# A change to a kernel

A Trainium2 kernel in raw Bass. Each change is traced through the code before it is run; then its result is given, and at the end why.

## The inputs

From the reference program:

~~~python
kernel_name = 'mk_seq_postln_d1_jaxref_r4_c0add1'
_drawn_inputs = setup_inputs
def setup_inputs(seed: int=0):
    np.random.seed(seed)
    _w = jnp.asarray
    def _L0_attn_setup():
        import jax, jax.numpy as jnp
        import numpy as np
        HIDDEN = 256
        STATE = 16
        BATCH = 4
        SEQ = 1024
        LN_EPS = 1e-05
        key = jax.random.key(seed)
        k_x, k_a, k_b, k_c, k_d = jax.random.split(key, 5)
        x = jax.random.normal(k_x, (BATCH, SEQ, HIDDEN), dtype=jnp.float32)
        A = jax.random.normal(k_a, (STATE, STATE), dtype=jnp.float32) * 0.1
        B = jax.random.normal(k_b, (STATE, HIDDEN), dtype=jnp.float32) * 0.1
        C = jax.random.normal(k_c, (HIDDEN, STATE), dtype=jnp.float32) * 0.1
        D = jax.random.normal(k_d, (HIDDEN, HIDDEN), dtype=jnp.float32) * 0.1
        gamma = jnp.ones((HIDDEN,), dtype=jnp.float32)
        beta = jnp.zeros((HIDDEN,), dtype=jnp.float32)
        return {'x': x, 'A': A, 'B': B, 'C': C, 'D': D, 'gamma': gamma, 'beta': beta}
    _L0_attn_in = _L0_attn_setup()
    def _L0_ffn_setup():
        import jax, jax.numpy as jnp
        import numpy as np
        BLOCK = 16
        _GRID = jnp.array([0.0, 0.5, 1.0, 1.5, 2.0, 3.0, 4.0, 6.0], dtype=jnp.float32)
        _MID = jnp.array([0.25, 0.75, 1.25, 1.75, 2.5, 3.5, 5.0], dtype=jnp.float32)
        def fp4_quant_dequant(x):
            shape = x.shape
            xb = x.reshape(shape[:-1] + (shape[-1] // BLOCK, BLOCK))
            scale = jnp.max(jnp.abs(xb), axis=-1, keepdims=True) / 6.0
            scale = jnp.maximum(scale, jnp.float32(1e-12))
            xn = xb / scale
            idx = jnp.searchsorted(_MID, jnp.abs(xn))
            q = _GRID[idx] * jnp.sign(xn) * scale
            return q.reshape(shape)
        def fp4_linear(x, w):
            xq = fp4_quant_dequant(x)
            wq = fp4_quant_dequant(w)
            return jnp.einsum('bsk,nk->bsn', xq, wq)
        key = jax.random.key(seed)
        k1, k2, k3, k4 = jax.random.split(key, 4)
        H, I = (256, 704)
        x = jax.random.normal(k1, (4, 1024, H), dtype=jnp.float32)
        w_gate = jax.random.normal(k2, (I, H), dtype=jnp.float32) * 0.02
        w_up = jax.random.normal(k3, (I, H), dtype=jnp.float32) * 0.02
        w_down = jax.random.normal(k4, (H, I), dtype=jnp.float32) * 0.02
        return {'x': x, 'w_gate': w_gate, 'w_up': w_up, 'w_down': w_down}
    _L0_ffn_in = _L0_ffn_setup()
    _d = {'L0_attn_x': _L0_attn_in['x'], 'L0_attn_A': _L0_attn_in['A'], 'L0_attn_B': _L0_attn_in['B'], 'L0_attn_C': _L0_attn_in['C'], 'L0_attn_D': _L0_attn_in['D'], 'L0_attn_gamma': _L0_attn_in['gamma'], 'L0_attn_beta': _L0_attn_in['beta'], 'L0_ffn_w_gate': _L0_ffn_in['w_gate'], 'L0_ffn_w_up': _L0_ffn_in['w_up'], 'L0_ffn_w_down': _L0_ffn_in['w_down']}
    _x0 = _d['L0_attn_x']
    _d['L0_attn_x'] = jax.random.normal(jax.random.fold_in(jax.random.key(seed), 1), (4, 2048, 256), dtype=_x0.dtype)
    del _x0
    return _d
def setup_inputs(seed=0):
    import zlib
    import numpy as np
    out = dict(_drawn_inputs(seed))
    spreads = {'L0_attn_gamma': (1.0, 0.2), 'L0_attn_beta': (0.0, 0.1)}
    factors = {}
    for name, (base, spread) in spreads.items():
        noise = np.random.default_rng([zlib.crc32(name.encode()), seed]).standard_normal(out[name].shape)
        drawn = base * np.exp(spread * noise) if base else spread * noise
        out[name] = jnp.asarray(drawn.astype(out[name].dtype))
    for name, factor in factors.items():
        out[name] = (out[name] * factor).astype(out[name].dtype)
    return out
~~~

## The kernel

This version passes the check below. Parts that the changes do not touch are left out, as marked.

~~~python
from contextlib import ExitStack
import concourse.bass as bass
from concourse import mybir
F32 = mybir.dt.float32
F32R = mybir.dt.float32r
ALU = mybir.AluOpType
ACT = mybir.ActivationFunctionType
AX_X = mybir.AxisListType.X
P = 128
CHUNK = 8
SUPER = 8
BLOCK = 16
# ... lines 13 to 18 left out
def ssm_fp4_ffn(nc, x, A, B, C, D, gamma, beta, w_gate, w_up, w_down, out):
# ... lines 20 to 42 left out
    NKD = len(KD)
# ... lines 44 to 49 left out
    W_GROUPS = [(0, "gu", 0, 2), (1, "gu", 2, 2), (1, "gu", 4, 2), (2, "gu", 6, 2), (2, "gu", 8, 1),
                (3, "gu", 9, 2), (4, "dA", 0, 0), (4, "dB", 0, 0), (5, "dA", 1, 0), (5, "dB", 1, 0)]
# ... lines 52 to 58 left out
    with ExitStack() as ctx:
        def sb(name, shape, dt=F32):
            return ctx.enter_context(nc.sbuf_tensor(name, shape, dt))
        def bank(name):
            return ctx.enter_context(nc.psum_tensor(name, [P, 512], F32))
        def sem(name):
            return ctx.enter_context(nc.semaphore(name))
        ident = sb("ident", [P, P])
        neg_half = sb("neg_half", [P, 1])
        eps = sb("eps", [P, 1])
        unread = sb("unread", [P, 1])
# ... lines 70 to 84 left out
        bRaw = sb("bRaw", [N, H])
        csum = sb("csum", [P, 4])
        power = sb("power", [N, 2 * SQUARES, N])
        qRev = sb("qRev", [N, CHUNK + 1, N])
        gPair = sb("gPair", [P, KH, 3 * N])
        tMat = sb("tMat", [P, P])
        sRev = sb("sRev", [N, 2 * SUPER, N])
        fLast = sb("fLast", [N, CHUNKS])
        carry = sb("carry", [N, BATCH, SPB + 1])
        enter = sb("enter", [P, SUPERS])
        FREE = 2 * W_COLS
        scratch = sb("scratch", [P, FREE + 17 * H])
        wX = scratch[:, 0:W_COLS]
        wM = scratch[:, W_COLS:2 * W_COLS]
        wAm = sb("wAm", [P, 3, W_COLS // BLOCK])
        wTwice = sb("wTwice", [P, KH, P])
        def view(at, width, copies):
            assert at + width <= FREE + 17 * H
            part = scratch[:, at:at + width]
            return part if copies == 1 else part.rearrange("p (b k) -> p b k", b=copies)
        DOWN = WG_ROWS * H
        x1 = view(0, CHUNK * H, CHUNK)
        hAm = view(CHUNK * H, 4 * FB, 4)
        hSc = view(CHUNK * H + 4 * FB, 4 * FB, 4)
        hRc = view(CHUNK * H + 8 * FB, 4 * FB, 4)
        outTile = view(DOWN, RING * H, RING)
        hTail = view(DOWN + RING * H, 2 * P, 2)
        silu = view(W_COLS, 2 * FF, 2)
        hx = view(W_COLS + 2 * FF, 2 * FF, 2)
        hq = view(W_COLS + DOWN, 2 * FF, 2)
        xTile = view(FREE, RING * H, RING)
        xb = view(FREE + 4 * H, RING * H, RING)
        x1p = view(FREE + 8 * H, RING * H, RING)
        xq = view(FREE + 12 * H, 2 * H, 2)
        xm = view(FREE + 14 * H, 2 * H, 2)
        junk = view(FREE + 16 * H, H, 1)
        assert CHUNK * H + 12 * FB <= DOWN and 4 * FF <= DOWN
        xtHi = sb("xtHi", [P, 2, KH, P], F32R)
        xtLo = sb("xtLo", [P, 2, KH, P], F32R)
        htHi = sb("htHi", [P, 2, NKD, P], F32R)
        htLo = sb("htLo", [P, 2, NKD, P], F32R)
        xtTile = sb("xtTile", [P, RING, KH, P])
        stTile = sb("stTile", [P, RING, P], F32R)
        tHi = sb("tHi", [P, 2, KH, P], F32R)
        tLo = sb("tLo", [P, 2, KH, P], F32R)
        qPad = htHi[:, :, 0:SUPER // 2, :].bitcast(F32)
        cHi = xtHi[0:N, 0, :, :].rearrange("p c k -> p (c k)")
        cLo = xtLo[0:N, 0, :, :].rearrange("p c k -> p (c k)")
        nr2t = sb("nr2t", [P, CHUNK]); nr3t = sb("nr3t", [P, CHUNK])
        ms1 = sb("ms1", [P, CHUNK]); ve1t = sb("ve1t", [P, CHUNK]); rs1 = sb("rs1", [P, CHUNK])
        sum2 = sb("sum2", [P, CHUNK]); nm2t = sb("nm2t", [P, CHUNK]); ss2 = sb("ss2", [P, CHUNK])
        ve2t = sb("ve2t", [P, CHUNK]); rs2 = sb("rs2", [P, CHUNK])
        sum3 = sb("sum3", [P, CHUNK]); nm3t = sb("nm3t", [P, CHUNK]); ss3 = sb("ss3", [P, CHUNK])
        ve3t = sb("ve3t", [P, CHUNK]); rs3 = sb("rs3", [P, CHUNK])
        xAm = sb("xAm", [P, 4, HB]); xSc = sb("xSc", [P, 4, HB]); xRc = sb("xRc", [P, 4, HB])
        gu = ctx.enter_context(nc.psum_tensor("gu", [P, 3 * 512], F32))
        yb = bank("yb")
        turned = ctx.enter_context(nc.psum_tensor("turned", [P, 2 * 512], F32))
        grid = ctx.enter_context(nc.psum_tensor("grid", [P, 2 * 512], F32))
        GU_CUTS = [(0, 512), (512, 1024), (1024, GU)]
        amH = gu[:, GU:GU + FB]
        xt = turned[:, 0:H]
        ht = turned[:, H:H + NKD * P]
        db = turned[:, 512:512 + H]
        hm = grid[:, 0:FF]
        pwBank = gu[:, 0:512]
        gBank = [gu[:, 512:1024], grid[:, 0:512]]
        xtBank = [[yb[:, 0:512], gu[:, 1024:1536]], [grid[:, 0:512], gu[:, 1024:1536]]]
        dBank = turned[:, 512:1024]
        cBank = turned[:, 0:512]
        wbanks = [turned[:, 0:512], grid[:, 512:1024]]
        fBank = [gu[:, 512:1024], turned[:, 512:1024]]
        chainBank = [gu[:, 0:512], grid[:, 0:512]]
# ... lines 158 to 164 stand in the diff
        s_sums = sem("s_sums"); s_sumc = sem("s_sumc"); s_local = sem("s_local"); s_tDiag = sem("s_tDiag"); s_tMat = sem("s_tMat"); s_dc = sem("s_dc"); s_last = sem("s_last"); s_wzero = sem("s_wzero"); s_wtwice = sem("s_wtwice")
        s_link = [sem("s_link0"), sem("s_link1")]; s_linkc = [sem("s_linkc0"), sem("s_linkc1")]
        s_st_ps = sem("s_st_ps"); s_sthi = sem("s_sthi"); s_states = sem("s_states")
        s_wmax = sem("s_wmax"); s_wsum = sem("s_wsum"); s_wam = sem("s_wam"); s_wxn = sem("s_wxn"); s_wm = sem("s_wm"); s_wg = sem("s_wg")
        s_wq = sem("s_wq"); s_wt = sem("s_wt"); s_whi = sem("s_whi"); s_wlo = sem("s_wlo")
        s_ld = [sem(f"s_ld{r}") for r in range(RING)]
        s_ldt = [sem(f"s_ldt{r}") for r in range(RING)]
        s_ldx = [sem(f"s_ldx{r}") for r in range(RING)]
        s_st = [sem(f"s_st{r}") for r in range(RING)]
        s_thi = sem("s_thi"); s_tlo = sem("s_tlo")
        s_y = sem("s_y"); s_sq1 = sem("s_sq1"); s_ve1 = sem("s_ve1"); s_pow1 = sem("s_pow1")
        s_nr2 = sem("s_nr2"); s_nr3 = sem("s_nr3")
        s_u = sem("s_u"); s_xb = sem("s_xb"); s_x1p = sem("s_x1p")
        s_nm2 = sem("s_nm2"); s_sq2 = sem("s_sq2"); s_ve2 = sem("s_ve2"); s_pow2 = sem("s_pow2")
        s_x1 = sem("s_x1"); s_amx = sem("s_amx"); s_xnx = sem("s_xnx"); s_mx = sem("s_mx")
        s_gx = sem("s_gx"); s_qx = sem("s_qx"); s_tx = sem("s_tx"); s_xhi = sem("s_xhi"); s_xlo = sem("s_xlo")
        s_gate = sem("s_gate"); s_up = sem("s_up"); s_silu = sem("s_silu"); s_h = sem("s_h")
        s_hi = sem("s_hi"); s_lo = sem("s_lo"); s_t = sem("s_t")
        s_amh = sem("s_amh"); s_xnh = sem("s_xnh"); s_mh = sem("s_mh"); s_gh = sem("s_gh"); s_qh = sem("s_qh")
        s_dn = sem("s_dn")
        s_r = sem("s_r"); s_nm3 = sem("s_nm3"); s_sq3 = sem("s_sq3"); s_ve3 = sem("s_ve3")
        s_pow3 = sem("s_pow3"); s_out = sem("s_out")
        s_xam = sem("s_xam"); s_xsc = sem("s_xsc"); s_xsum = sem("s_xsum")
        s_ham = sem("s_ham"); s_hsc = sem("s_hsc"); s_hsum = sem("s_hsum")
        s_dve = sem("s_dve")
        dve_own = [0]
        x_v = x.rearrange("b (h p t) d -> (b h) p t d", p=P, t=CHUNK)
        out_v = out.rearrange("b (h p t) d -> (b h) p t d", p=P, t=CHUNK)
        def blocks(ap):
            return ap.rearrange("p (b k) -> p b k", k=BLOCK)
        def each_block(ap, n):
            return ap.unsqueeze(2).to_broadcast([P, n, BLOCK])
        PEELED = 2
        def copied(eng, u):
            eng.wait_ge(s_xtc, sum(k not in VECTOR_COPIES for k in range(u + 1)))
            if min(VECTOR_COPIES) <= u:
                eng.wait_ge(s_xtcv, sum(k in VECTOR_COPIES for k in range(u + 1)))
        def run(eng, ops, first):
            last = max(lag for _, lag in ops)
            def step(h, i, inside):
                for op, lag in ops:
                    if inside or 0 <= CHUNK * h + i - lag < TILES:
                        op(h, i - lag)
            for h in range(PEELED):
                for i in range(CHUNK):
                    if CHUNK * h + i >= first:
                        step(h, i, False)
            with eng.Fori(PEELED, HALVES) as h:
                for i in range(CHUNK):
                    step(h, i, True)
            for i in range(last):
                step(HALVES, i, False)
        def done(h, m):
            return h * CHUNK + (m + 1)
        def done_dma(h, m):
            return h * (16 * CHUNK // RING) + 16 * (m // RING + 1)
        def w_target(g, low):
            _, what, k, n = W_GROUPS[g]
            src = wbanks[g % 2]
            if what == "gu":
                dst = (wguLo if low else wguHi)[:, :, k * P:(k + n) * P].rearrange("p c (r k) -> p r c k", k=P)
                return dst, src[:, 0:n * KH * P].rearrange("p (r c k) -> p r c k", r=n, c=KH)
            first = 0 if what == "dA" else KDA
            return ((wdLo if low else wdHi)[:, first:first + KDA, k * P:(k + 1) * P],
                    src[:, 0:KDA * P].rearrange("p (c k) -> p c k", k=P))
        TAIL = 5
        def is_late(h, m):
            return isinstance(h, int) and h * CHUNK + m >= TILES - TAIL
        HALF = KDA * P
        SPLIT = 1
        def is_last(h, m):
            return isinstance(h, int) and h * CHUNK + m >= TILES - SPLIT
        def part(h, m, k):
# ... lines 238 to 254 left out
        def as_f32(ap):
            return ap.bitcast(F32)
# ... lines 257 to 264 left out
        def _(sp):
# ... lines 266 to 297 left out
            sp.wait_ge(s_pad, 1)
            for q, part_ in enumerate((cHi, cLo, cHi)):
                sp.dma_start(as_f32(cStack[N * q:N * q + N, :]), as_f32(part_)).then_inc(s_cstack, 16)
            load_x(4)
            load_x(5)
            sp.wait_ge(s_qpad0, 1)
            for c in range(SUPER):
                r = SUPER - 1 - c
                sp.dma_start(qPad[N * r:N * r + N, c // 4, c % 4, :],
                             qRev[:, 0:CHUNK, :].rearrange("p a n -> p (a n)")).then_inc(s_qpad, 16)
# ... lines 308 to 319 left out
            def load_states(h, m):
# ... lines 321 to 328 left out
                for q, part_ in enumerate((statesHi, statesHi, statesLo)):
                    if isinstance(tile, int) and tile == 0 and q % 2 == 0:
                        sp.wait_ge(s_states if q else s_sthi, 1)
                    sp.dma_start(as_f32(stTile[N * q:N * q + N, r, :]), as_f32(part_[rows, cols])).then_inc(s_ld[r], 16)
# ... lines 333 to 356 left out
        def _(pool):
            nc.gpsimd.memset(neg_half[:, :], -0.5).then_inc(s_half, 1)
            nc.gpsimd.memset(ident[:, :], 0.0).then_inc(s_const, 1)
# ... lines 360 to 363 left out
            pool.wait_ge(s_const, 1)
            nc.gpsimd.affine_select(out=ident[:, :], in_=ident[:, :], compare_op=ALU.not_equal, fill=1.0,
                                    base=0, pattern=[[-1, P]], channel_multiplier=1).then_inc(s_const, 1)
            pool.wait_ge(s_const, 2)
            nc.gpsimd.tensor_copy(tMat[:, :], ident[:, :]).then_inc(s_tDiag, 1)
            nc.gpsimd.memset(qPad, 0.0).then_inc(s_qpad0, 1)
            nc.gpsimd.memset(as_f32(cStack[:, :]), 0.0)
            nc.gpsimd.memset(as_f32(stTile[:, :, :]), 0.0).then_inc(s_pad, 1)
# ... lines 372 to 389 left out
            def w_twice():
                pool.wait_ge(s_wlo, len(W_GROUPS))
                nc.gpsimd.tensor_copy(wdHi[REST:P, NKD - 1, :], as_f32(wdLo[REST:P, NKD - 1, :])).then_inc(s_wzero, 1)
                nc.gpsimd.tensor_copy(wdLo[0:REST, NKD - 1, :], as_f32(wdHi[0:REST, NKD - 1, :])).then_inc(s_wzero, 1)
                pool.wait_ge(s_wzero, 2)
                nc.gpsimd.memset(as_f32(wdLo[REST:P, NKD - 1, :]), 0.0).then_inc(s_wzero, 1)
# ... lines 396 to 410 left out
            def t_lo(h, m):
                pool.wait_ge(s_thi, done(h, m))
                nc.gpsimd.tensor_tensor(tLo[:, m % 2, :, :], tile_columns(h, m), as_f32(tHi[:, m % 2, :, :]),
# ... lines 414 to 511 left out
        def _(act):
# ... lines 513 to 531 left out
            act.wait_ge(s_half, 1)
            nc.scalar.activation(unread[:, :], neg_half[:, :], ACT.Silu)
            act.wait_ge(s_const, 2)
            def pw_init():
                act.wait_ge(s_small, 32)
                nc.scalar.copy(power[:, 0, :], aRaw[:, :]).then_inc(s_pwc, 1)
                nc.scalar.copy(qRev[:, CHUNK, :], ident[0:N, 0:N]).then_inc(s_pwc, 1)
                nc.scalar.copy(sRev[:, SUPER, :], ident[0:N, 0:N]).then_inc(s_pwc, 1)
# ... lines 540 to 550 left out
            def sums_copy(p):
                act.wait_ge(s_sums, BPP * (p + 1))
                nc.scalar.copy(as_f32(statesHi[:, p * 512:(p + 1) * 512]), fBank[p][:, :]).then_inc(s_sumc, 1)
# ... lines 554 to 598 left out
            def silu_gate(h, m):
                act.wait_ge(s_gate, done(h, m))
                nc.scalar.activation(silu[:, m % 2, :], gu[:, 0:FF], ACT.Silu).then_inc(s_silu, 1)
# ... lines 602 to 711 left out
            xt_copy(29)
            xt_copy(30)
            nm2(0, 0)
            xt_copy(31)
            sq2(0, 0)
            mean_square(0, 1)
            ve2(0, 0)
            ve1(0, 1)
            t_hi(0, 3)
            nr2(0, 0)
            norm2(0, 0)
            sums_copy(1)
            w_hi(8)
            nm2(0, 1)
            sq2(0, 1)
            last_states(1)
            x_abs(0, 0)
            ve2(0, 1)
            mean_square(0, 2)
            w_hi(9)
            ve1(0, 2)
            nr2(0, 1)
            t_hi(0, 4)
            norm2(0, 1)
            x_hi(0, 0)
            nm2(0, 2)
            sq2(0, 2)
            ve2(0, 2)
            mean_square(0, 3)
            x_abs(0, 1)
            t_hi(0, 5)
            ve1(0, 3)
            nr2(0, 2)
            norm2(0, 2)
            silu_gate(0, 0)
            nm2(0, 3)
            x_hi(0, 1)
            sq2(0, 3)
            x_abs(0, 2)
            ve2(0, 3)
            mean_square(0, 4)
            t_hi(0, 6)
            ve1(0, 4)
            nr2(0, 3)
            norm2(0, 3)
            silu_gate(0, 1)
            nm2(0, 4)
            x_hi(0, 2)
            sq2(0, 4)
            x_abs(0, 3)
            ve2(0, 4)
            nr2(0, 4)
            norm2(0, 4)
            h_abs(0, 0)
            mean_square(0, 5)
            t_hi(0, 7)
            ve1(0, 5)
            states_hi(1)
            h_abs(0, 1)
            silu_gate(0, 2)
            nm2(0, 5)
            x_abs(0, 4)
            h_hi(0, 0)
            mean_square(0, 6)
            sq2(0, 5)
            ve1(0, 6)
            ve2(0, 5)
            x_hi(0, 3)
            run(act, [(norm3, 11), (nm3, 9), (sq3, 9), (nr2, 3), (norm2, 3), (t_hi, 0), (h_hi, 7), (h_abs, 6),
                      (silu_gate, 5), (nm2, 2), (x_hi, 4), (sq2, 2), (nr3, 10), (ve2, 2), (mean_square, 1),
                      (x_abs, 3), (ve1, 1), (ve3, 9)], FILLED["act"])
        @block.vector
        def _(dve):
            def own(ins):
# ... lines 786 to 791 stand in the diff
                own(nc.vector.tensor_reduce(csum[:, 0:KH], dBank.rearrange("p (c k) -> p c k", c=KH), AX_X, ALU.add))
                own(nc.vector.tensor_scalar(csum[:, KH:2 * KH], csum[:, 0:KH], -1.0 / H, None, ALU.mult))
                for c in range(KH):
                    bias = csum[:, KH + c:KH + c + 1]
                    own(nc.vector.tensor_scalar(dHi[:, c, :], dBank[:, c * H:(c + 1) * H], bias, None, ALU.add))
                    ins = nc.vector.scalar_tensor_tensor(out=dLo[:, c, :], in0=dBank[:, c * H:(c + 1) * H], scalar=bias,
                                                         in1=as_f32(dHi[:, c, :]), op0=ALU.add, op1=ALU.subtract)
                ins.then_inc(s_dDone, 1)
                dve.wait_ge(s_dT, 2)
                own(nc.vector.tensor_reduce(csum[0:N, 0:1], cBank[0:N, 0:H], AX_X, ALU.add))
                own(nc.vector.tensor_scalar(csum[0:N, 1:2], csum[0:N, 0:1], -1.0 / H, None, ALU.mult))
                own(nc.vector.tensor_scalar(cHi, cBank[0:N, 0:H], csum[0:N, 1:2], None, ALU.add))
                nc.vector.scalar_tensor_tensor(out=cLo, in0=cBank[0:N, 0:H], scalar=csum[0:N, 1:2], in1=as_f32(cHi),
                                               op0=ALU.add, op1=ALU.subtract).then_inc(s_dDone, 1)
            def xt_copy(u):
                dve.wait_ge(s_xt, u + 1)
                nc.vector.tensor_copy(x_columns(u), xtBank[u // 16][u % 2]).then_inc(s_xtcv, 1)
            def w_max(k):
                at, n = W_PIECES[k]
                b0, nb = at // BLOCK, n // BLOCK
                for q, (first, count) in enumerate(((0, 1), (1, 3), (2, 1), (4, 1))):
                    if k == first:
                        dve.wait_ge(s_wload[q], 16 * count)
                nc.vector.tensor_reduce(wAm[:, 0, b0:b0 + nb], blocks(wX[:, at:at + n]), AX_X, ALU.max,
                                        apply_absolute_value=True).then_inc(s_wmax, 1)
            def w_recip(k):
                at, n = W_PIECES[k]
                b0, nb = at // BLOCK, n // BLOCK
                am, sc, up_ = (wAm[:, q, b0:b0 + nb] for q in range(3))
                dve.wait_ge(s_wmax, k + 1)
                nc.vector.tensor_scalar(sc, am, SIXTH, MIN_SCALE, ALU.mult, ALU.max)
                own(nc.vector.tensor_scalar(up_, am, SIXTH_UP, MIN_SCALE, ALU.mult, ALU.max))
                nc.vector.reciprocal(am, up_).then_inc(s_wam, 1)
            def w_sum(k):
                at, n = W_PIECES[k]
                wx, wm = wX[:, at:at + n], wM[:, at:at + n]
                dve.wait_ge(s_wm, k + 1)
                nc.vector.scalar_tensor_tensor(out=wx, in0=wm, scalar=LEAST, in1=wx, op0=ALU.max,
                                               op1=ALU.add).then_inc(s_wsum, 1)
            def w_grid(k):
                at, n = W_PIECES[k]
                wx, wm = wX[:, at:at + n], wM[:, at:at + n]
                dve.wait_ge(s_wsum, k + 1)
                nc.vector.scalar_tensor_tensor(out=wm, in0=wm, scalar=LEAST, in1=wx, op0=ALU.max,
                                               op1=ALU.subtract, reverse1=True).then_inc(s_wg, 1)
            def w_lo(g):
                dve.wait_ge(s_whi, g + 1)
                hi, _ = w_target(g, 0)
                dst, src = w_target(g, 1)
                nc.vector.tensor_tensor(dst, src, as_f32(hi), ALU.subtract).then_inc(s_wlo, 1)
            def link(p, k):
                bank_ = chainBank[p]
                ent = enter[:, p * SPP:(p + 1) * SPP]
                mine = carry[:, p * BPP:(p + 1) * BPP, :]
                dve.wait_ge(s_link[p], k + 1)
                if k == 0:
                    ins = nc.vector.tensor_copy(ent, bank_[:, 0:SPP])
                elif k == 1:
                    dve.wait_ge(s_last, p + 1)
                    ins = nc.vector.tensor_tensor(mine[:, :, 1:], by_batch(bank_[0:N, 0:SPP]),
                                                  last_chunks(p, SUPER - 1), ALU.add)
                elif k < ROUNDS + 2:
                    d = 2 ** (k - 2)
                    ins = nc.vector.tensor_tensor(mine[:, :, 1 + d:], mine[:, :, 1 + d:],
                                                  by_batch(bank_[0:N, 0:SPP])[:, :, 0:SPB - d], ALU.add)
                else:
                    ins = nc.vector.tensor_tensor(ent, ent, bank_[:, 0:SPP], ALU.add)
                ins.then_inc(s_linkc[p], 1)
            def states_lo(p):
                dve.wait_ge(s_sthi, p + 1)
                cols = slice(p * 512, (p + 1) * 512)
                nc.vector.tensor_tensor(statesLo[:, cols], fBank[p][:, :], as_f32(statesHi[:, cols]),
                                        ALU.subtract).then_inc(s_states, 1)
            def scale_gamma(h, m):
# ... lines 866 to 899 left out
            def x_lo(h, m):
                dve.wait_ge(s_xhi, done(h, m))
                nc.vector.tensor_tensor(xtLo[:, m % 2, :, :].rearrange("p c k -> p (c k)"), xt,
                                        as_f32(xtHi[:, m % 2, :, :]).rearrange("p c k -> p (c k)"),
                                        ALU.subtract).then_inc(s_xlo, 1)
            def times_up(h, m):
                dve.wait_ge(s_silu, done(h, m))
                dve.wait_ge(s_up, done(h, m))
                nc.vector.tensor_tensor(hx[:, m % 2, :], silu[:, m % 2, :], gu[:, FF:GU], ALU.mult).then_inc(s_h, 1)
# ... lines 909 to 942 left out
            def h_lo(h, m):
                if not is_last(h, m):
                    dve.wait_ge(s_hi, done(h, m))
                if is_last(h, m):
                    for k in range(2):
                        dve.wait_ge(s_hi, part(h, m, k))
                        part_ = slice(KDA * k, KDA * (k + 1))
                        nc.vector.tensor_tensor(htLo[:, m % 2, part_, :].rearrange("p c k -> p (c k)"), last_ht[k],
                                                as_f32(htHi[:, m % 2, part_, :]).rearrange("p c k -> p (c k)"),
                                                ALU.subtract).then_inc(s_lo, 1)
                    return
                nc.vector.tensor_tensor(htLo[:, m % 2, :, :].rearrange("p c k -> p (c k)"), ht,
                                        as_f32(htHi[:, m % 2, :, :]).rearrange("p c k -> p (c k)"),
# ... lines 956 to 1012 left out
            xt_copy(28)
            w_lo(6)
            scale_gamma(0, 0)
            add_x(0, 0)
            scale_gamma(0, 1)
            x_max(0, 0)
            add_x(0, 1)
            x_scale(0, 0)
            w_lo(7)
            x_recip(0, 0)
            w_lo(8)
            x_sum(0, 0)
            x_grid(0, 0)
            w_lo(9)
            link(1, 0)
            scale_gamma(0, 2)
            x_max(0, 1)
            add_x(0, 2)
            x_scale(0, 1)
            x_lo(0, 0)
            x_recip(0, 1)
            link(1, 1)
            x_sum(0, 1)
            x_grid(0, 1)
            link(1, 2)
            scale_gamma(0, 3)
            x_max(0, 2)
            add_x(0, 3)
            x_scale(0, 2)
            x_recip(0, 2)
            x_lo(0, 1)
            times_up(0, 0)
            link(1, 3)
            x_sum(0, 2)
            h_max(0, 0)
            x_grid(0, 2)
            h_scale(0, 0)
            link(1, 4)
            h_recip(0, 0)
            x_max(0, 3)
            scale_gamma(0, 4)
            x_scale(0, 3)
            add_x(0, 4)
            link(1, 5)
            x_recip(0, 3)
            x_lo(0, 2)
            times_up(0, 1)
            link(1, 6)
            h_max(0, 1)
            x_sum(0, 3)
            h_scale(0, 1)
            link(1, 7)
            x_grid(0, 3)
            h_recip(0, 1)
            x_max(0, 4)
            h_sum(0, 0)
            x_scale(0, 4)
            h_grid(0, 0)
            x_recip(0, 4)
            states_lo(1)
            scale_gamma(0, 5)
            h_sum(0, 1)
            add_x(0, 5)
            h_grid(0, 1)
            times_up(0, 2)
            h_lo(0, 0)
            x_sum(0, 4)
            h_max(0, 2)
            x_lo(0, 3)
            h_scale(0, 2)
            h_recip(0, 2)
            add_x1(0, 0)
            run(dve, [(x_grid, 2), (scale_gamma, 0), (x_max, 1), (add_x, 0), (x_scale, 1), (h_lo, 5), (x_recip, 1),
                      (h_sum, 4), (times_up, 3), (h_grid, 4), (x_lo, 2), (h_max, 3), (add_x1, 5), (h_scale, 3),
# ... lines 1087 to 1096 stand in the diff
                    for k in range(KH):
                        ins = nc.tensor.transpose(dBank[:, c * H + k * P:c * H + (k + 1) * P],
                                                  dRaw[:, k, c * P:(c + 1) * P], ident[:, :])
                ins.then_inc(s_dT, 1)
                for k in range(KH):
                    ins = nc.tensor.transpose(cBank[0:N, k * P:(k + 1) * P], cRaw[:, k, :], ident[:, :])
                ins.then_inc(s_dT, 1)
            def pw(e):
                return power[:, 2 * e, :]
            def pwT(e):
                return power[:, 2 * e + 1, :]
            def powers(e):
                pe.wait_ge(s_pwc, POWER_COPIES[e])
                if e == 0:
                    nc.tensor.transpose(pwBank[0:N, 0:N], aRaw[:, :], ident[0:N, 0:N]).then_inc(s_pw, 1)
                    return
                nc.tensor.matmul(pwBank[0:N, 0:N], pwT(e - 1), pw(e - 1), start=True, stop=True)
                ins = nc.tensor.matmul(pwBank[0:N, N:2 * N], pw(e - 1), pwT(e - 1), start=True, stop=True)
                if e <= LOG_C + LOG_S:
                    rev, e0 = (qRev, e) if e <= LOG_C else (sRev, e - LOG_C)
                    n_new = 2 ** (e0 - 1)
                    ins = nc.tensor.matmul(pwBank[0:N, 2 * N:(2 + n_new) * N], pw(e - 1),
                                           rev[:, CHUNK - n_new:CHUNK, :].rearrange("p a n -> p (a n)"),
                                           start=True, stop=True)
                ins.then_inc(s_pw, 1)
            def g_products():
                pe.wait_ge(s_pwc, POWER_COPIES[LOG_C + 1])
                for c in range(KH):
                    nc.tensor.matmul(gBank[c][:, 0:2 * N], bRaw[:, c * P:(c + 1) * P],
                                     qRev[:, CHUNK - 1:CHUNK + 1, :].rearrange("p a n -> p (a n)"),
                                     start=True, stop=True).then_inc(s_g, 1)
            def x_transposes(u):
                h, t = u // 4, 2 * (u % 4)
                if u % 4 == 0:
                    pe.wait_ge(s_xload[h], 16)
                if u == 16:
                    pe.wait_ge(s_gc, KH)
                if u >= 2:
                    copied(pe, u - 2)
                to = xtBank[u // 16][u % 2]
                for q in range(2 * KH):
                    ins = nc.tensor.transpose(to[:, q * P:(q + 1) * P], xT[:, h, t + q // KH, q % KH, :], ident[:, :])
                ins.then_inc(s_xt, 1)
            def w_transposes(g):
                piece, what, k, n = W_GROUPS[g]
                pe.wait_ge(s_wq, piece + 1)
                if g == 0:
                    pe.wait_ge(s_dDone, 2)
                if g >= 2:
                    pe.wait_ge(s_wlo, g - 1)
                to = wbanks[g % 2]
                if what == "gu":
                    for q in range(n * KH):
                        at = k * H + q * P
                        ins = nc.tensor.transpose(to[:, q * P:(q + 1) * P], wM[:, at:at + P], ident[:, :])
                else:
                    for q, row in enumerate(KD[:KDA] if what == "dA" else KD[KDA:]):
                        at = WG_ROWS * H + k * FF + row
                        if row + P <= FF:
                            ins = nc.tensor.transpose(to[:, q * P:(q + 1) * P], wM[:, at:at + P], ident[:, :])
                            continue
                        pe.wait_ge(s_wtwice, k + 1)
                        ins = nc.tensor.transpose(to[:, q * P:(q + 1) * P], wTwice[:, k, :], ident[:, :])
                ins.then_inc(s_wt, 1)
            def pair_sums(b):
                pe.wait_ge(s_gc, KH)
                copied(pe, 4 * KH * (b + 1) - 1)
                if b % BPP == 0:
                    pe.wait_ge(s_dDone, 1)
                cols = slice(b % BPP * CPB, (b % BPP + 1) * CPB)
                for late in range(2):
                    for c in range(KH):
                        for q in range(CHUNK // 2):
                            t = CHUNK - 2 - 2 * q + late
# ... lines 1171 to 1176 left out
            def chunk_states(p):
                pe.wait_ge(s_sumc, p + 1)
                pe.wait_ge(s_tMat, 16 * (CHUNK // 2 - 1))
                nc.tensor.matmul(fBank[p][:, :], tMat[:, :], as_f32(statesHi[:, p * 512:(p + 1) * 512]),
# ... lines 1181 to 1183 left out
            def link(p, k):
                to = chainBank[p]
                mine = carry[:, p * BPP:(p + 1) * BPP, :]
                if k == 0:
                    pe.wait_ge(s_last, p + 1)
                    pe.wait_ge(s_pwc, POWER_COPIES[LOG_C + LOG_S + 1])
                    copied(pe, GROUPS - 2 if p else 0)
                    for c in range(SUPER - 1):
                        ins = nc.tensor.matmul(to[:, 0:SPP], flat(sRev[:, 2 + c:2 + c + SUPER, :]), last_chunks(p, c),
                                               start=(c == 0), stop=(c == SUPER - 2))
                    ins.then_inc(s_link[p], 1)
                    return
                pe.wait_ge(s_linkc[p], k)
                if k == 1:
                    nc.tensor.matmul(to[0:N, 0:SPP], pwT(LOG_C), enter[0:N, p * SPP:(p + 1) * SPP],
                                     start=True, stop=True).then_inc(s_link[p], 1)
                elif k < ROUNDS + 2:
                    pe.wait_ge(s_pwc, POWER_COPIES[LOG_C + LOG_S + k - 1])
                    nc.tensor.matmul(to[0:N, 0:SPP], pwT(LOG_C + LOG_S + k - 2), mine[:, :, 1:],
                                     start=True, stop=True).then_inc(s_link[p], 1)
                elif k == ROUNDS + 2:
                    nc.tensor.matmul(to[:, 0:SPP], flat(sRev[:, 1:1 + SUPER, :]), mine[:, :, 0:SPB],
                                     start=True, stop=True).then_inc(s_link[p], 1)
                else:
                    pe.wait_ge(s_qpad, 16 * SUPER)
                    cols = fBank[p][:, :].rearrange("p (s c) -> p s c", c=SUPER)
                    for c in range(SUPER):
                        ins = nc.tensor.matmul(cols[:, :, c], qPad[:, c // 4, c % 4, :], enter[:, p * SPP:(p + 1) * SPP],
                                               start=False, stop=True, skip_group_check=True)
                    ins.then_inc(s_st_ps, 1)
            def split_products(to, terms, first=True, last=True):
                passes = [(l, r) for (lh, ll), (rh, rl) in terms for l, r in ((lh, rh), (lh, rl), (ll, rh))]
                for q, (l, r) in enumerate(passes):
                    ins = nc.tensor.matmul(to, l, r, start=(first and q == 0), stop=(last and q == len(passes) - 1))
                return ins
            def layer(h, m):
                r = m % RING
                tile = h * CHUNK + m
                if isinstance(tile, int) and tile == 0:
                    copied(pe, 15)
                    pe.wait_ge(s_cstack, 48)
                pe.wait_ge(s_tlo, done(h, m))
                pe.wait_ge(s_ld[r], 3 * done_dma(h, m))
                if not isinstance(tile, int) or tile >= 1:
                    pe.wait_ge(s_x1p, done(h, m - 1))
                nc.tensor.matmul(yb[:, 0:H], stTile[:, r, :], cStack[:, :], start=True, stop=False)
                split_products(yb[:, 0:H], [((tHi[:, m % 2, c, :], tLo[:, m % 2, c, :]), (dHi[:, c, :], dLo[:, c, :]))
                                            for c in range(KH)], first=False).then_inc(s_y, 1)
            def x_turn(h, m):
                tile = h * CHUNK + m
                pe.wait_ge(s_qx, done(h, m))
                if not isinstance(tile, int) or tile >= 3:
                    pe.wait_ge(s_lo, done(h, m - 3))
                elif tile == 0:
                    pe.wait_ge(s_wlo, len(W_GROUPS))
                for c in range(KH):
                    ins = nc.tensor.transpose(xt[:, c * P:(c + 1) * P], xm[:, m % 2, c * P:(c + 1) * P], ident[:, :])
                ins.then_inc(s_tx, 1)
            def ffn_up(k):
                first, last = GU_CUTS[k]
                def op(h, m):
                    tile = h * CHUNK + m
                    if k == 0:
                        pe.wait_ge(s_xlo, done(h, m))
                    if not isinstance(tile, int) or tile >= 1:
                        pe.wait_ge([s_silu, s_h, s_hsc][k], done(h, m - 1))
                    elif k == 0:
                        pe.wait_ge(s_linkc[0], LINKS - 1)
                        pe.wait_ge(s_pwc, POWER_COPIES[SQUARES])
                    elif k == 1:
                        pe.wait_ge(s_states, 1)
                    else:
                        copied(pe, GROUPS - 1)
                    ins = split_products(gu[:, first:last],
                                         [((xtHi[:, m % 2, c, :], xtLo[:, m % 2, c, :]),
                                           (wguHi[:, c, first:last], wguLo[:, c, first:last])) for c in range(KH)])
                    if k >= 1:
                        ins.then_inc([s_gate, s_up][k - 1], 1)
# ... lines 1262 to 1275 stand in the diff
                    if not is_late(h, m - 1):
                        pe.wait_ge(s_r, done(h, m - 1))
                else:
                    pe.wait_ge(s_states, PAIRS)
                if isinstance(tile, int) and tile + 2 >= TILES:
                    pe.wait_ge(s_xlo, TILES)
                else:
                    pe.wait_ge(s_xlo, done(h, m + 2))
                for q, row in enumerate(KD):
                    rows = hq[:, m % 2, row:row + P] if q < NKD - 1 else hTail[:, m % 2, :]
                    if is_last(h, m):
                        if q == KDA:
                            ins.then_inc(s_t, 1)
                            pe.wait_ge(s_qh, part(h, m, 1))
                            if is_last(h, m - 1):
                                pe.wait_ge(s_lo, part(h, m - 1, 1))
                        at = q % KDA * P
                        ins = nc.tensor.transpose(last_ht[q // KDA][:, at:at + P], rows, ident[:, :])
                        continue
                    ins = nc.tensor.transpose(ht[:, q * P:(q + 1) * P], rows, ident[:, :])
                ins.then_inc(s_t, 1)
            def ffn_down(h, m):
                tile = h * CHUNK + m
                if isinstance(tile, int) and tile == 0:
                    pe.wait_ge(s_wzero, 3)
                to = down_bank(h, m)
                if is_late(h, m):
                    pe.wait_ge(s_x1p, TILES)
# ... lines 1304 to 1310 stand in the diff
                if is_last(h, m):
                    split_products(to, terms[0:KDA], last=False)
                    pe.wait_ge(s_lo, part(h, m, 1))
                    split_products(to, terms[KDA:], first=False, last=False)
                else:
                    split_products(to, terms, last=False)
                nc.tensor.matmul(to, htHi[:, m % 2, NKD - 1, :], wdHi[:, NKD - 1, :], start=False, stop=False)
# ... lines 1318 to 1338 stand in the diff
            powers(6)
            x_transposes(4)
            x_transposes(5)
            powers(7)
            x_transposes(6)
            x_transposes(7)
            powers(8)
            powers(9)
            pair_sums(0)
            powers(10)
            x_transposes(8)
            x_transposes(9)
            x_transposes(10)
            x_transposes(11)
            w_transposes(0)
            x_transposes(12)
            x_transposes(13)
            x_transposes(14)
            x_transposes(15)
            pair_sums(1)
            w_transposes(1)
            chunk_states(0)
            x_transposes(16)
            w_transposes(2)
            link(0, 0)
            x_transposes(17)
            x_transposes(18)
            link(0, 1)
            w_transposes(3)
            link(0, 2)
            x_transposes(19)
            link(0, 3)
            x_transposes(20)
            link(0, 4)
            link(0, 5)
            link(0, 6)
            x_transposes(21)
            link(0, 7)
            x_transposes(22)
            x_transposes(23)
            link(0, 8)
            pair_sums(2)
            w_transposes(4)
            x_transposes(24)
            x_transposes(25)
            w_transposes(5)
            x_transposes(26)
            x_transposes(27)
            w_transposes(6)
            layer(0, 0)
            x_transposes(28)
            x_transposes(29)
            w_transposes(7)
            x_transposes(30)
            x_transposes(31)
            layer(0, 1)
            pair_sums(3)
            w_transposes(8)
            chunk_states(1)
            layer(0, 2)
            w_transposes(9)
            link(1, 0)
            x_turn(0, 0)
            link(1, 1)
            layer(0, 3)
            gu0(0, 0)
            link(1, 2)
            gu1(0, 0)
            x_turn(0, 1)
            gu2(0, 0)
            link(1, 3)
            layer(0, 4)
            gu0(0, 1)
            link(1, 4)
# ... lines 1413 to 1450 left out
~~~

## The check

Each version is built for the chip and then run in the instruction-level simulator with its race detector on. The run must end, and the outputs must be finite and agree with the reference within bounds. A version can fail by a data race, a semaphore race, a deadlock, NaN or inf, wrong values, a read of memory that it has not written, or a refusal by the build. The simulator fills memory that was never written with NaN and refuses most reads of bytes that still belong to an earlier tile. The race detector takes semaphore waits and drains, with what follows from them, as order. Queue order serves between TensorE's matmuls and transposes, except in the row-tile case below; on another engine it does not order a compute instruction's write after an earlier compute instruction's read, whatever the distance. It also counts as data races, when nothing orders them, two engines on one PSUM bank and 32-partition quadrant, reads included; two matmuls from different row tiles of one tiling mode into one bank and quadrant; and two Pool instructions in which different Q7 cores both read or both write the same 16 partitions, the cores being counted from each operand's start partition. A wait on an engine's compute instruction covers its earlier compute instructions. Most reads of SBUF or PSUM bytes last written under another tensor's name are refused, padding included.

## Change 1, to the kernel above

~~~diff
--- before.py
+++ after.py
@@ -158,7 +158,7 @@
         s_small = sem("s_small"); s_bcast = sem("s_bcast")
         s_wload = [sem(f"s_wload{q}") for q in range(4)]
         s_xload = [sem(f"s_xload{h}") for h in range(HALVES)]
-        s_const = sem("s_const"); s_half = sem("s_half"); s_qpad0 = sem("s_qpad0"); s_qpad = sem("s_qpad"); s_cstack = sem("s_cstack"); s_pad = sem("s_pad")
+        s_const = sem("s_const"); s_half = sem("s_half"); s_ones = sem("s_ones"); s_qpad0 = sem("s_qpad0"); s_qpad = sem("s_qpad"); s_cstack = sem("s_cstack"); s_pad = sem("s_pad")
         s_dT = sem("s_dT"); s_dDone = sem("s_dDone")
         s_pw = sem("s_pw"); s_pwc = sem("s_pwc"); s_g = sem("s_g"); s_gc = sem("s_gc")
         s_xt = sem("s_xt"); s_xtc = sem("s_xtc"); s_xtcv = sem("s_xtcv")
@@ -786,6 +786,7 @@
                 dve_own[0] += 1
                 ins.then_inc(s_dve, 1)
                 dve.wait_ge(s_dve, dve_own[0])
+            nc.vector.memset(as_f32(htLo[:, 0, 0, :]), 1.0).then_inc(s_ones, 1)
             dve.wait_ge(s_const, 2)
             def d_prep():
                 dve.wait_ge(s_dT, 1)
@@ -1087,10 +1088,10 @@
                       (x_sum, 1), (h_recip, 3)], FILLED["dve"])
         @block.tensor
         def _(pe):
-            pe.wait_ge(s_const, 2)
-            def busy(n):
+            ones = as_f32(htLo[:, 0, 0, :])
+            def unread(n, to, what=ident[:, :]):
                 for _ in range(n):
-                    nc.tensor.matmul(wbanks[1][:, 0:P], ident[:, :], ident[:, :], start=True, stop=True)
+                    nc.tensor.matmul(to[:, 0:P], what, what, start=True, stop=True)
             def d_and_c():
                 pe.wait_ge(s_dc, 32)
                 for c in range(KH):
@@ -1262,14 +1263,11 @@
                 return op
             def is_ending(h, m):
                 return isinstance(h, int) and h * CHUNK + m >= TILES - 3
-            def unread(to):
-                for _ in range(4):
-                    nc.tensor.matmul(to[:, 0:P], ident[:, :], ident[:, :], start=True, stop=True)
             def h_turn(h, m):
                 tile = h * CHUNK + m
                 if is_ending(h, m) and tile >= TILES - 2:
                     pe.wait_ge(s_silu, TILES)
-                    unread(gu)
+                    unread(4, gu)
                 pe.wait_ge(s_qh, part(h, m, 0) if is_last(h, m) else done(h, m))
                 if not isinstance(tile, int) or tile >= 1:
                     pe.wait_ge(s_lo, part(h, m - 1, 0) if is_last(h, m - 1) else done(h, m - 1))
@@ -1304,7 +1302,7 @@
                     if is_late(h, m - 1):
                         pe.wait_ge(s_r, done(h, m - 1))
                 if is_ending(h, m):
-                    unread(to)
+                    unread(4, to)
                 pe.wait_ge(s_lo, part(h, m, 0) if is_last(h, m) else done(h, m))
                 terms = [((htHi[:, m % 2, q, :], htLo[:, m % 2, q, :]), (wdHi[:, q, :], wdLo[:, q, :]))
                          for q in range(NKD - 1)]
@@ -1318,21 +1316,25 @@
                 nc.tensor.matmul(to, htLo[:, m % 2, NKD - 1, :], wdLo[:, NKD - 1, :], start=False,
                                  stop=True).then_inc(s_dn, 1)
             gu0, gu1, gu2 = (ffn_up(k) for k in range(3))
-            busy(10)
+            pe.wait_ge(s_ones, 1)
+            unread(12, wbanks[1], ones)
+            pe.wait_ge(s_const, 2)
             d_and_c()
             powers(0)
-            busy(1)
+            unread(1, wbanks[1])
+            unread(1, wbanks[1])
             powers(1)
-            busy(1)
+            unread(1, wbanks[1])
+            unread(1, wbanks[1])
             powers(2)
-            busy(1)
+            unread(1, wbanks[1])
             powers(3)
-            busy(1)
+            unread(1, wbanks[1])
             g_products()
             x_transposes(0)
             x_transposes(1)
             powers(4)
-            busy(1)
+            unread(1, wbanks[1])
             powers(5)
             x_transposes(2)
             x_transposes(3)
~~~

### Trace

1. The diff, hunk by hunk.
 - The semaphore line gains `s_ones`.
 - The Vector block gains a memset of `as_f32(htLo[:, 0, 0, :])` to 1.0 before its `s_const` wait, with `s_ones` += 1.
 - The TensorE block loses its opening `pe.wait_ge(s_const, 2)`. It defines `ones` as that same slice. `busy(n)` becomes `unread(n, to, what=ident[:, :])`.
 - The old local `unread(to)` goes, and `h_turn` calls `unread(4, gu)`.
 - `ffn_down` calls `unread(4, to)`.
 - The start now waits for `s_ones` at 1, issues 12 products of `ones` into `wbanks[1]`, then waits for `s_const` at 2. `busy(1)` becomes one or two `unread(1, wbanks[1])`.

2. Python names. `unread` is also the [P, 1] SBUF tensor that ScalarE uses in `nc.scalar.activation(unread[:, :], neg_half[:, :], ACT.Silu)`. Does the new function hide it? The `def unread` is local to the TensorE `_(pe)`, as the removed one was; the ScalarE function keeps the outer name. `as_f32` is defined above the engine blocks, and `what=ident[:, :]` is evaluated once, at a point where `ident` exists. Both tail callers now pass the count first: `unread(4, gu)` gives `gu[:, 0:P]` four times and `unread(4, to)` gives `to[:, 0:P]` four times, the same instructions as the old `range(4)`. The names resolve. Part of the TensorE schedule is left out; the diff has no hunk there.

3. The semaphore `s_ones`. One increment (memset, +1) and one wait (`pe.wait_ge(s_ones, 1)`), with no clear. No other increment can meet the wait. The memset stands ahead of `dve.wait_ge(s_const, 2)` and needs nothing from another engine, so no cycle goes through it. The printed semaphores, with `RING` groups of four and eight halves, come to under the 256 on the core, of which some are reserved, so one more likely fits.

4. Operands of the memset and of the first products. `htLo` is `[P, 2, NKD, P]` F32R; the slice `[:, 0, 0, :]` is [128, 128], unit step, 512 bytes per partition. The memset writes a 4-byte dtype to SBUF from VectorE, which is legal. The matmul takes both operands from SBUF as fp32, K = 128, M = 128, N = 128, and writes 128 fp32 columns, 512 bytes of one 2 KiB bank. Each result is 128.0, finite. Could the F32R name be a problem with plainly written bytes? In the values it is not: the real F32R reads of `htLo` come only in `ffn_down`, after `h_lo` has rewritten the slice; the ones are read through an F32 view.

5. Who writes the ones before the first read? The Vector memset, under the name `htLo`, and its increment rides on the memset itself; TensorE waits for 1. The alias `qPad` sits on `htHi`, and `cHi`, `cLo` on `xtHi`, `xtLo`, so Pool's memset of `qPad`, the eight DMAs into it and the `cStack` DMAs touch other bytes. No printed line other than this memset and `h_lo` writes `htLo`.

6. Who overwrites the ones? `h_lo(0, 0)` writes `htLo[:, 0, :, :]`. On VectorE, queue order does not place a write after TensorE's earlier reads, so is there a semaphore path? `h_lo(0, 0)` does `dve.wait_ge(s_hi, done(0, 0))`, value 1. `s_hi` is raised by ScalarE's `h_hi(0, 0)`, whose lines are left out, but whose job is the high part of `ht`; `ht` is produced by `h_turn(0, 0)`, which ends in `ins.then_inc(s_t, 1)`. TensorE's `h_turn` comes long after the 12 products on the same queue, and a wait on an engine's compute instruction covers its earlier compute instructions. Independently, `times_up(0, 0)` on VectorE waits `s_up` at 1, raised by `gu2(0, 0)` on TensorE, also after the 12 products, and VectorE itself passes that wait before `h_lo(0, 0)`. This second path is entirely in printed lines. The write after read is closed. The write after write goes by the same path: memset, `s_ones`, TensorE, `s_up`, VectorE. `h_lo(0, 1)` uses slot 1 and `h_lo(0, 2)` slot 0 again, later still.

7. The removed leading wait. What relied on `s_const` at 2? Every reader of `ident`: `d_and_c`, `powers(0)`, the later `unread` calls. The order is now 12 products of `ones`, then `pe.wait_ge(s_const, 2)`, then `d_and_c()`. The 12 products pass `what=ones`, so both operands are `htLo` and none reads `ident`. Pool's affine_select therefore still completes before the first `ident` read.

8. The bank. `wbanks[1]` is `grid[:, 512:1024]`. Before `w_transposes(1)` do others touch it? `gBank[1]` and `xtBank[1][0]` are `grid[:, 0:512]`, `chainBank[1]` likewise; `pwBank` is `gu[:, 0:512]`; `dBank`, `cBank`, `wbanks[0]` lie in `turned`. `hm`, 704 columns from the start of `grid`, reaches into this bank but only from the FFN phase. The first reader of `wbanks[1]` is the copy of group 1, after `s_wt` reaches 2. All `unread(1, wbanks[1])` calls stand before `w_transposes(0)`, so no reading engine meets them.

9. Neighbours of the single calls. First trip: after `powers(0)` two products, then `powers(1)`; `powers(1)` waits `s_pwc` itself. Middle: after `powers(2)` one product, as before. Last: after `powers(4)` one product. Each is `start=True` in a bank other than that of `powers`, so no written bits of `pwBank` or of an open group are cleared. Row tiles: `powers` works with K = 16 and the fillers with K = 128, but their banks differ, so the row-tile rule has no common bank. `w_transposes(1)` then follows in queue order and overwrites columns, since these transposes do not accumulate.

10. The tail fillers. `ffn_down` places `unread(4, to)` after its bank waits and before `split_products(to, terms, ...)` whose first product has `start=True`, so the 1s are overwritten. `h_turn` keeps `pe.wait_ge(s_silu, TILES)` before `unread(4, gu)`. Nothing differs from before.

11. Weighing. No fault was reached. The riskiest new access is the borrowing of `htLo[:, 0, 0, :]`: its first read is closed by `pe.wait_ge(s_ones, 1)` and its reuse by `dve.wait_ge(s_up, done(h, m))` in `times_up(0, 0)` ahead of `h_lo(0, 0)`. The early reads of `ident` are closed by the moved `pe.wait_ge(s_const, 2)`. The forecast is that the version passes, with a small remainder for left-out lines.

Verdict before the run: it passes the check (chance of passing: 93 in 100).

### Result

The version passed the check. It also gave the right result on a Trainium2 chip.

## Why change 1 passed

A near version failed with a data race:

~~~text
RaceCondition: Single-core race (core 0)
WRITE(htLo) without proper synchronization with prior op READ(htLo) which is PE instruction #4, but this WRITE is only synchronized with PE instructions through #0.
Prior Instruction I-3245 :  PE Matmult out=[dt.float32@grid_set+512:[[1024, 128], [1, 128]]] in=[dt.float32@htLo_set:[[1536, 128], [1, 128]], dt.float32@htLo_set:[[1536, 128], [1, 128]]] start_tensor_calc=True stop_tensor_calc=True tile_size=(128, 128) tile_position=(0, 0) 
Current Instruction I-2219 : DVE Memset out=[dt.float32@htLo_set:[[1536, 128], [1, 128]]] mode=Const constant=1065353216  update:S[s_ones]++1
~~~

From that version to this one:

~~~diff
--- before.py
+++ after.py
@@ -1090,7 +1090,7 @@
         def _(pe):
             ones = as_f32(htLo[:, 0, 0, :])
-            def unread(n, to):
+            def unread(n, to, what=ident[:, :]):
                 for _ in range(n):
-                    nc.tensor.matmul(to[:, 0:P], ones, ones, start=True, stop=True)
+                    nc.tensor.matmul(to[:, 0:P], what, what, start=True, stop=True)
             def d_and_c():
                 pe.wait_ge(s_dc, 32)
@@ -1317,5 +1317,6 @@
                                  stop=True).then_inc(s_dn, 1)
             gu0, gu1, gu2 = (ffn_up(k) for k in range(3))
-            unread(12, wbanks[1])
+            pe.wait_ge(s_ones, 1)
+            unread(12, wbanks[1], ones)
             pe.wait_ge(s_const, 2)
             d_and_c()
~~~

The easiest break was the new operand `ones`, a slice of `htLo` that VectorE fills and TensorE reads at once. The engines run unsynchronized, as the Trainium skill's overview says, so program text gives no order. The line that keeps it right is `pe.wait_ge(s_ones, 1)` before `unread(12, wbanks[1], ones)`, met by the increment carried by the memset itself.

The near version had the memset with `s_ones` but no wait on it before the products, and its `unread` always read `ones`. Its message names exactly that pair: the DVE Memset I-2219, updating `S[s_ones]`, against the PE read I-3245, a Matmult from `htLo` into `grid` at column 512, which is `wbanks[1]`. The memset was ordered with PE only "through #0", the read was #4. The rule comes from the check: only waits and drains, with what follows from them, order two engines.

The later reuse is closed too. `times_up(0, 0)` makes VectorE wait for `s_up`, raised by `gu2(0, 0)` after the twelve products, before `h_lo(0, 0)` writes the slice. All other fillers take the default `ident[:, :]`, issued after `pe.wait_ge(s_const, 2)`, so none reads `htLo` once `h_lo` writes there.

The trace in hindsight. Steps 5 and 6 decided it: the `s_ones` wait for the first read, the `s_up` wait for the reuse.

Step 7 is false in "Every reader of `ident`: `d_and_c`, `powers(0)`, the later `unread` calls". On TensorE, `x_transposes`, `w_transposes`, `x_turn` and `h_turn` read it as well, and ScalarE's `pw_init` and Pool's `tensor_copy` into `tMat` copy from it, beside the `affine_select` that fills it in place. The TensorE ones all stand after the moved wait, ScalarE has its own `act.wait_ge(s_const, 2)` and Pool's copy its own `pool.wait_ge(s_const, 2)`, so the conclusion stands.

Step 8's first reader of `wbanks[1]` and step 6's path through `h_hi` rested on left-out lines. The pass settles both doubts for the simulator, and the chip run gave the right result.

To carry over. When warm-up products are switched to a borrowed buffer so that they can start earlier, check that the reading engine waits for the fill before the first product, and that the buffer's real writer is ordered after the last one.
